# A change to a kernel

A Trainium2 kernel in raw Bass. Each change is traced through the code before it is run; then its result is given, and at the end why.

## The inputs

From the reference program:

~~~python
kernel_name = 'mk_adaln_d1_jaxref_r8_a5ae19'
~~~

The reference program's inputs, by name, type and shape:

~~~text
L0_attn_x: float32 [2, 1024, 128]
L0_attn_in_proj_f: float32 [512, 128]
L0_attn_conv_w_f: float32 [256, 4]
L0_attn_conv_b_f: float32 [256]
L0_attn_x_proj_f: float32 [96, 256]
L0_attn_dt_w_f: float32 [256, 64]
L0_attn_dt_b_f: float32 [256]
L0_attn_A_log_f: float32 [256, 16]
L0_attn_D_f: float32 [256]
L0_attn_out_proj_f: float32 [128, 256]
L0_attn_in_proj_b: float32 [512, 128]
L0_attn_conv_w_b: float32 [256, 4]
L0_attn_conv_b_b: float32 [256]
L0_attn_x_proj_b: float32 [96, 256]
L0_attn_dt_w_b: float32 [256, 64]
L0_attn_dt_b_b: float32 [256]
L0_attn_A_log_b: float32 [256, 16]
L0_attn_D_b: float32 [256]
L0_attn_out_proj_b: float32 [128, 256]
L0_attn_ln_w: float32 [128]
L0_attn_ln_b: float32 [128]
L0_ffn_Wg: float32 [8, 128]
L0_ffn_W1: float32 [8, 128, 512]
L0_ffn_b1: float32 [8, 512]
L0_ffn_W2: float32 [8, 512, 128]
L0_ffn_b2: float32 [8, 128]
L0_c: float32 [2, 128]
L0_wmod: float32 [128, 768]
~~~

## The kernel

This version passes the check below. Parts that the changes do not touch are left out, as marked.

~~~python
import numpy as np
import concourse.bass as bass
from concourse import mybir
from contextlib import ExitStack
NB, L, D = 2, 1024, 128
DI, DS, DC, DR = 256, 16, 4, 64
E, TOPK, F = 8, 64, 512
P = 128
NH = DI // P
NBLK = L // P
CH = 512
NCH = L // CH
BPC = CH // P
XD = DR + 2 * DS
NU = 2 * NB
NG = NU * DS
# ... lines 17 to 21 left out
NBIAS = 2 * NH
WPARTS = [("a_log", 2 * NH * DS), ("dskip", 2 * NH),
          ("in_x", 2 * DI), ("in_z", 2 * DI), ("xproj", 2 * NH * XD), ("outproj", 2 * NH * D),
          ("wg", E), ("b1", E * FC), ("b2", E), ("bias", 2 * NBIAS), ("convc", 2 * NH * DC)]
WAT, WCOLS = {}, 0
for _name, _n in WPARTS:
    WAT[_name] = WCOLS
# ... lines 29 to 35 stand in the diff
POW_AT = (9, 15)
NORM_ITEM_AT = {("LT", 0): 0, ("LT", 1): 1, ("LG", 0): 3, ("ST", 0): 7, ("ST", 1): 8, ("PT", 0): 31}
SOFTMAX_AT, CHOOSE_AT, SLOTS_AT = 6, 10, 28
CHOOSE_STEPS = [t for t in range(CHOOSE_AT, SLOTS_AT) if t % 9 != 0]
assert len(CHOOSE_STEPS) == 2 * (TOPK // 8)
def parts_of(kind):
    return 4 if kind == "X" else 2
def schedule():
    parts = [[] for _ in range(NT)]
    for u in range(NU):
        items = []
        if u + 1 < NU:
            items += [("X", 0, u + 1)]
            items += [(k, j, u - 1) for k, j in LAST_ITEMS] if u > 0 else [("Z", j, u) for j in range(4)]
            items += [("X", j, u + 1) for j in range(1, 4)]
            items += [("B", 0, u + 1), ("B", 1, u + 1), ("BT", 0, u + 1)]
            items += [("DT", j, u + 1) for j in range(4)] + [("Z", j, u + 1) for j in range(4)]
            items += [("DU", j, u + 1) for j in range(4)]
        at = NH * DS * u
        for it in items:
            for p in range(0, parts_of(it[0]), 2):
                parts[at] += [(it, p), (it, p + 1)]
                at += 1
        assert at <= NH * DS * (u + 1) - 2
    at = NH * DS * (NU - 1)
    for (k, j), t in NORM_ITEM_AT.items():
        parts[at + t] += [((k, j, 0), 0), ((k, j, 0), 1)]
    for k, j in LAST_ITEMS:
        t = min(t for t in range(3, NH * DS) if not parts[at + t])
        parts[at + t] += [((k, j, NU - 2), 0), ((k, j, NU - 2), 1)]
    ends = [[it for it, p in row if p == parts_of(it[0]) - 1] for row in parts]
# ... lines 67 to 69 left out
GATES_AT, ADD_LN_AT = 9, (11, 13)
ORDER = [(k, j, 0) for k, j in FIRST_ITEMS]
ORDER += [it for it in ENDS if it is not None]
NLAST = len(ORDER)
ORDER += [(k, j, NU - 1) for k, j in LAST_ITEMS] + [(k, j, 1) for k, j in NORM_ITEMS]
# ... lines 75 to 81 stand in the diff
    u, t = divmod(e, DS * NH)
    if u + 1 == NU or t not in (SP_AT + 1, SP_AT + 2):
        return None
    return t - SP_AT - 1
def build_block(nc, x_d, mod_d, wpack_d, bcast_d, dtw_d, w1_d, w2_d, crow_d, out_d):
# ... lines 87 to 91 left out
    with ctx:
        def sb(name, shape):
            return ctx.enter_context(nc.sbuf_tensor(name, shape, fp32))
        def pb(name, shape):
            return ctx.enter_context(nc.psum_tensor(name, shape, fp32))
        def sem(name):
            return ctx.enter_context(nc.semaphore(name))
        x = sb("x", [P, NB, NBLK, D])
        acc = sb("acc", [P, NB, NBLK, D])
        hT = sb("hT", [P, NB, L + 2 * PAD])
        wp = sb("wp", [P, WCOLS])
        bias3 = ctx.enter_context(nc.sbuf_tensor("bias3", [3, 2, NH, P], mybir.dt.bfloat16))
        ones3 = ctx.enter_context(nc.sbuf_tensor("ones3", [3, 1], mybir.dt.bfloat16))
        part16 = ctx.enter_context(nc.sbuf_tensor("part16", [P, 2, NBIAS], mybir.dt.bfloat16))
        part32 = sb("part32", [P, NBIAS, 3])
        lnv = sb("lnv", [P, 2, D])
        dtw = sb("dtw", [DR, 2, DI])
# ... lines 109 to 112 left out
        duT = [area2[:, p, 0] for p in range(2)]
        gz = [area2[:, p, 1] for p in range(2)]
        bT = sb("bT", [P, 2, NBLK, DS])
# ... lines 116 to 119 left out
        dBuT = sb("dBuT", [P, 2, NBLK, DI])
# ... lines 121 to 127 left out
        Aneg = sb("Aneg", [P, 2, NH, DS])
# ... lines 129 to 133 left out
        g0 = sb("g0", [P, NB, D])
        g1 = sb("g1", [P, NB, D])
# ... lines 136 to 141 left out
        dBu = [pb(f"dBu{i}", [P, CH]) for i in range(3)]
        pro = pb("pro", [P, CH])
        def bank(it):
            n = NUMBER[it]
            if n >= NLAST:
                return [pro, dBu[1]][(n - NLAST) % 2]
            if n < NFIRST:
                return [pro, yT[:, 0, 0:BPC], yT[:, 0, BPC:NBLK], yT[:, 1, 0:BPC], yT[:, 1, BPC:NBLK]][n % 5]
            return pro
        def flat(b):
            return b[:, :] if len(b.shape) == 2 else b.rearrange("p n t -> p (n t)")
        def wait_x(eng, half, c, u):
            if u == 0:
# ... lines 155 to 161 stand in the diff
        s_v = sem("ln_and_dt_weights_loaded")
        s_c = sem("consts_ready")
        xvar_ready = sem("xvar_ready")
        xrstd_ready = sem("xrstd_ready")
        tanhc_ready = sem("tanhc_ready")
# ... lines 167 to 169 left out
        gab_ready = sem("gab_ready")
        modt_ready = sem("modt_ready")
        xn_ready = sem("xn_ready")
        xn_turned = sem("xn_turned")
        ht_ready = sem("ht_ready")
        parts_ready = sem("bias_parts_ready")
        parts_turned = sem("bias_parts_turned")
        xh_ready = sem("first_projection_ready")
        acc0_ready = sem("first_tap_ready")
        taps_ready = sem("first_taps_ready")
# ... lines 180 to 185 stand in the diff
        gab_kept = sem("gab_kept")
        pro_ready = sem("pro_ready")
        item_act = sem("item_act")
        item_dve = sem("item_dve")
        tanh_ready = sem("tanh_ready")
# ... lines 191 to 203 left out
        dve_step = sem("dve_step")
# ... lines 205 to 243 left out
        def wait_item(eng, *it):
            if it[0] in BY_ACT:
                eng.wait_ge(item_act, count_of(it, BY_ACT))
            else:
                eng.wait_ge(item_dve, count_of(it, BY_DVE))
        def chunks(u):
            return range(NCH) if u % 2 == 0 else range(NCH - 1, -1, -1)
        def wait_delta(eng, half, u):
            if u == 0:
                wait_item(eng, "DT", half * NCH + NCH - 1, 0)
# ... lines 254 to 263 left out
        gtemp = acc[:, 1, 0:3 * NB, :].rearrange("p n d -> p (n d)").rearrange("p (i s) -> p i s", i=3)
# ... lines 265 to 268 left out
        modp = area3[:, 4, 0:NB + 6 * D]
        cT, wmod = modp[:, 0:NB], modp[:, NB:NB + 6 * D]
# ... lines 271 to 276 left out
        w1s = dBuT[:, :, :, :].rearrange("p a b c -> p (a b c)").rearrange("p (e f) -> p e f", e=E)
# ... lines 278 to 300 left out
        gcol = sb("gcol", [P, NB, NPAIR])
        gtmp = th[:, 3 * P:3 * P + NB * NPAIR * E].rearrange("p (b q e) -> p b q e", b=NB, q=NPAIR)
        top8 = sb("top8", [E, TOPK // 8, 8])
        block = ctx.enter_context(nc.Block())
# ... lines 305 to 320 stand in the diff
                    wait_item(sp, "B", 1, u)
                    sp.dma_start(crow_d[u], xdbl[DR + DS:XD, :]).then_inc(c_stored, 16)
                    sp.wait_ge(c_stored, 16 * (u + 1))
                if g >= 3:
                    sp.wait_ge(hc_done, NH * (g - 2))
                if g == NG - DS // 2:
                    wait_item(sp, "X", 3, NU - 1)
                    sp.wait_ge(var_ready, 2)
                    wait_item(sp, "LG", 0, 0)
                    for dst, lo, hi in ((w2a, 0, 4), (w2b, 4, 6), (w2c, 6, 8)):
                        sp.dma_start(dst, w2_d[lo:hi].rearrange("e (c p) h -> p e c h", p=P)).then_inc(s_w2, 16)
                sp.dma_start(Cb[:, g % 3, :], crow_d[u, s:s + 1, :].partition_broadcast(P)).then_inc(cb_ready[g % 3], 16)
            sp.wait_ge(dbu_ready, NCH * NT)
            sp.dma_start(w1s, w1_d.rearrange("e h f -> h e f")).then_inc(s_w1, 16)
            for b in range(NB):
                for c in range(NCH):
                    ns = slice(c * BPC, (c + 1) * BPC)
                    sp.wait_ge(x2_ready, NCH * b + c + 1)
                    sp.dma_start(out_d[b].rearrange("(n p) d -> p n d", p=P)[:, ns, :], x[:, b, ns, :]).then_inc(s_out, 16)
            sp.wait_ge(s_out, 16 * NB * NCH)
        @block.gpsimd
        def _(g_):
# ... lines 343 to 364 left out
            def pool_du(half, u):
                _, _, par = unit(u)
                wait_delta(g_, half, u)
                for c in range(NCH):
                    wait_item(g_, "X", half * NCH + c, u)
                g_.tensor_tensor(du[:, half, :], delta[par][:, half, :], xc[par][:, half, :],
                                 ALU.mult).then_inc(du_ready, 1)
# ... lines 372 to 377 left out
            for e in range(NT):
                g = e // NH
                if product_at(e) is not None:
                    pool_du(product_at(e), e // (DS * NH) + 1)
                if e == NT - 1:
                    break
                g_.wait_ge(scan_done, NCH * (e + 1))
# ... lines 385 to 387 left out
                g_.tensor_tensor(hc[:, e % 3, :], hs[:, e % 3, :], Cb[:, g % 3, :], ALU.mult).then_inc(hc_done, 1)
                if e - NH * DS * (NU - 2) in POW_AT:
                    rstd_pow(0)
                if e == NH * DS * (NU - 1) + 2:
# ... lines 392 to 396 left out
        def _(act):
# ... lines 398 to 407 left out
            act.wait_ge(modt_ready, 1)
            act.wait_ge(s_c, 10)
            def modulate(b):
                act.wait_ge(xn_turned, b + 1)
                for c in range(NCH):
                    src = yT[:, 0, c * BPC:(c + 1) * BPC].rearrange("p n t -> p (n t)") if b == 0 else dBu[1 + c][:, :]
                    last = nc.scalar.activation(hT[:, b, PAD + c * CH:PAD + (c + 1) * CH], src, ACT.Identity,
                                                bias=modT[:, 0, b:b + 1], scale=modT[:, 1, b:b + 1])
                last.then_inc(ht_ready, 1)
            modulate(0)
            def item_a(kind, j, u):
                b, dr, par = unit(u)
# ... lines 420 to 426 stand in the diff
                elif kind == "B":
                    if u > 0:
                        act.wait_ge(c_stored, 16 * u)
                    nc.scalar.activation(xdbl[:, j * CH:(j + 1) * CH], src[0:XD, :], ACT.Copy).then_inc(item_act, 1)
                elif kind == "DT":
                    dst, func = (delta[par], ACT.Softplus) if u == 0 else (pre, ACT.Identity)
                    nc.scalar.activation(dst[:, half, c * CH:(c + 1) * CH], src, func,
                                         bias=dtb(dr, half)).then_inc(item_act, 1)
                elif kind == "DU":
                    nc.scalar.activation(duT[par][:, c * BPC:(c + 1) * BPC, half * P:(half + 1) * P],
                                         src.rearrange("p (n d) -> p n d", n=BPC), ACT.Copy).then_inc(item_act, 1)
                elif kind == "LT":
                    nc.scalar.activation(lnT[:, u, j * CH:(j + 1) * CH], src, ACT.Identity, bias=modT[:, 3, u:u + 1],
                                         scale=modT[:, 4, u:u + 1]).then_inc(item_act, 1)
                elif kind == "YT":
                    nc.scalar.activation(yg[:, half, c * CH:(c + 1) * CH], src, ACT.Copy).then_inc(item_act, 1)
            def softplus(u):
                _, _, par = unit(u)
                wait_item(act, "DT", NH * NCH - 1, u)
                for half in range(NH):
                    nc.scalar.activation(delta[par][:, half, :], pre[:, half, :], ACT.Softplus).then_inc(delta_ready, 1)
            def exp_tile(e):
                u, s, half = e // (DS * NH), e // NH % DS, e % NH
                _, dr, par = unit(u)
                if s == 0:
                    wait_delta(act, half, u)
                if e >= 3:
                    act.wait_ge(scan_done, NCH * (e - 2))
                nc.scalar.activation(dA[:, e % 3, :], delta[par][:, half, :], ACT.Exp,
                                     scale=Aneg[:, dr, half, s:s + 1]).then_inc(da_ready, 1)
            def scale_block(g, n):
                u, s = divmod(g, DS)
                _, _, par = unit(u)
                return nc.scalar.activation(dBuT[:, g % 2, n, :], duT[par][:, n, :], ACT.Copy,
                                            scale=bT[:, par, n, s:s + 1])
            def scale_blocks(g, ns):
# ... lines 463 to 474 stand in the diff
                rs = slice(b * NBLK, (b + 1) * NBLK)
                nc.scalar.activation(lg[:, rs, :], lg[:, rs, :], ACT.Exp).then_inc(exp_ready, 1)
            act.wait_ge(scaled_ready, 1)
            for half in range(NH):
# ... lines 479 to 496 stand in the diff
                if e + 1 < NT:
                    exp_tile(e + 1)
                first = g + 1 < NG and (g + 1) % DS == 0
                if half == 0:
                    if g + 1 < NG:
                        scale_blocks(g + 1, low if first else high)
                else:
                    if first:
                        scale_blocks(g + 1, high)
                    if g + 2 < NG and (g + 2) % DS != 0:
                        scale_blocks(g + 2, low)
                if e and ENDS[e - 1] is not None:
                    item_a(*ENDS[e - 1])
                if e % (DS * NH) == SP_AT and g // DS + 1 < NU:
                    softplus(g // DS + 1)
                if e == NH * DS * (NU - 1) + SOFTMAX_AT - 1:
# ... lines 513 to 515 left out
            def gathered_tokens(b):
                act.wait_ge(gathered, b + 1)
                nc.scalar.activation(exT[:, b, :], dBu[0][:, :], ACT.Identity,
# ... lines 519 to 522 left out
            def keep_turned(b, m):
                q, c = divmod(m, NCH)
                act.wait_ge(turned, b * 2 * NPAIR + m + 1)
                nc.scalar.activation(onehotT[:, b, q, c * BPC:(c + 1) * BPC, :], yT[:, 1, c * BPC:(c + 1) * BPC],
                                     ACT.Copy).then_inc(kept_act, 1)
# ... lines 528 to 548 left out
            def keep_eo(b, q):
                act.wait_ge(gcol_ready, 1)
                act.wait_ge(eo_turned, b * NPAIR + q + 1)
                nc.scalar.activation(eo[:, b, q, :], down_bank(q)[:, P:2 * P], ACT.Copy,
# ... lines 553 to 570 left out
        def _(dve):
            cnt = [0]
            def step(ins):
                cnt[0] += 1
                ins.then_inc(dve_step, 1)
                dve.wait_ge(dve_step, cnt[0])
# ... lines 577 to 583 stand in the diff
                for n in rows:
                    last = nc.vector.bn_aggr(mv[:, n, :], st[:, n, :])
                step(last)
                nc.vector.tensor_scalar(rstd[:, rs], mv[:, rs, 1], EPS, None, ALU.add).then_inc(xvar_ready, 1)
            def x_norm(b):
                dve.wait_ge(xrstd_ready, b + 1)
                for n in range(NBLK):
                    r = b * NBLK + n
                    last = nc.vector.tensor_scalar(acc[:, b, n, :], x[:, b, n, :], mv[:, r, 0:1], rstd[:, r:r + 1],
                                                   ALU.subtract, ALU.mult)
                last.then_inc(xn_ready, 1)
            x_stats(0)
            dve.wait_ge(s_m, 16)
            dve.wait_ge(tanhc_ready, 1)
            step(nc.vector.tensor_scalar(scT[:, 1, :], cT, 0.5, None, ALU.mult))
            step(nc.vector.scalar_tensor_tensor(scT[:, 2, :], scT[:, 0, :], 1.0, scT[:, 1, :], ALU.add, ALU.mult))
# ... lines 600 to 602 left out
            x_norm(0)
            dve.wait_ge(s_w, 16)
            nc.vector.tensor_scalar(convc, convc, 0.5, None, ALU.mult)
            step(nc.vector.tensor_scalar(biasc, biasc, 0.5, None, ALU.mult))
            dve.wait_ge(mod_ready, 1)
            step(nc.vector.tensor_copy(modT[:, :, :], pro[:, 0:6 * NB].rearrange("p (j b) -> p j b", j=6)))
            nc.vector.tensor_scalar(modT[:, 1, :], modT[:, 1, :], 1.0, None, ALU.add)
            nc.vector.tensor_scalar(modT[:, 4, :], modT[:, 4, :], 1.0, None, ALU.add).then_inc(modt_ready, 1)
            nc.vector.tensor_copy(part16[:, 0, :], biasc).then_inc(scaled_ready, 1)
            def first_taps(half):
                dve.wait_ge(acc0_ready, half + 1)
                for k in range(DC - 2, -1, -1):
                    back = DC - 1 - k
                    ins = nc.vector.scalar_tensor_tensor(xc[0][:, half, back:L], xh(half)[:, 0:L - back],
                                                         convc[:, 0, half, k:k + 1], xc[0][:, half, back:L],
                                                         ALU.mult, ALU.add)
# ... lines 619 to 622 left out
            def first_x(half):
                dve.wait_ge(th0_ready, half + 1)
                nc.vector.scalar_tensor_tensor(xc[0][:, half, :], th0[half], 1.0, xc[0][:, half, :],
                                               ALU.add, ALU.mult).then_inc(x0_ready, 1)
            def first_du(half):
                wait_delta(dve, half, 0)
                nc.vector.tensor_tensor(du[:, half, :], delta[0][:, half, :], xc[0][:, half, :],
                                        ALU.mult).then_inc(du_ready, 1)
            def bias_parts():
                step(nc.vector.tensor_copy(part32[:, :, 0], part16[:, 0, :]))
                step(nc.vector.tensor_tensor(part32[:, :, 2], biasc, part32[:, :, 0], ALU.subtract))
                step(nc.vector.tensor_copy(part16[:, 1, :], part32[:, :, 2]))
# ... lines 635 to 640 stand in the diff
                    for k in range(DC):
# ... lines 642 to 650 stand in the diff
                nc.vector.tensor_scalar(Aneg[:, :, :, :], Aneg[:, :, :, :], -1.0, None, ALU.mult)
                dve.wait_ge(s_c, 10)
                for dr in range(2):
                    for half in range(NH):
                        at = WAT["dskip"] + dr * NH + half
                        last = nc.vector.tensor_scalar(dskip[:, dr, half, :], ident[:, :], wp[:, at:at + 1], None, ALU.mult)
                last.then_inc(others_ready, 1)
            def clamp_gate(out, g, sign, size):
                step(nc.vector.tensor_scalar(sign, g, 0.0, 2.0, ALU.is_ge, ALU.mult))
                step(nc.vector.scalar_tensor_tensor(size, g, -1.0, g, ALU.mult, ALU.max))
                step(nc.vector.tensor_scalar(size, size, 0.25, None, ALU.max))
                step(nc.vector.scalar_tensor_tensor(out, sign, -1.0, size, ALU.add, ALU.mult))
            def gates():
                dve.wait_ge(gab_kept, 1)
                clamp_gate(gtemp[:, 0, :], gtemp[:, 0, :], gtemp[:, 1, :], gtemp[:, 2, :])
                dve.wait_ge(s_v, 32)
                for b in range(NB):
                    ga = gtemp[:, 0, b * D:(b + 1) * D]
                    nc.vector.tensor_tensor(g1[:, b, :], ga, lnw, ALU.mult)
                    step(nc.vector.tensor_tensor(g0[:, b, :], ga, lnb, ALU.mult))
                clamp_gate(modT[:, 5, :], modT[:, 5, :], scT[:, 0, :], scT[:, 1, :])
                for b in range(NB):
                    nc.vector.tensor_scalar(b2g[:, b, :], w("b2"), modT[:, 5, b:b + 1], None, ALU.mult)
            def add_ln_b(b):
                step(nc.vector.tensor_tensor(x[:, b], x[:, b], g0[:, b:b + 1, :].to_broadcast([P, NBLK, D]), ALU.add))
            def item_v(kind, j, u):
                b, dr, par = unit(u)
                it = (kind, j, u)
                src = flat(bank(it))
                half, c = divmod(j, NCH)
                if kind == "X":
                    dve.wait_ge(tanh_ready, count_of(it, ("X", "Z")))
                    nc.vector.scalar_tensor_tensor(xc[par][:, half, c * CH:(c + 1) * CH], th[:, :], 1.0, src,
                                                   ALU.add, ALU.mult).then_inc(item_dve, 1)
                elif kind == "Z":
# ... lines 686 to 691 stand in the diff
                                          src[:, 0:NBLK * 2 * DS].rearrange("p (n s) -> p n s", n=NBLK)[:, :, 0:DS]
                                          ).then_inc(item_dve, 1)
                elif kind == "LG":
                    rs = slice(u * NBLK, (u + 1) * NBLK)
                    logits = src[:, 0:NBLK * E].rearrange("p (r e) -> p r e", e=E)
                    dve.wait_ge(pro_ready, NUMBER[it] + 1)
                    step(nc.vector.tensor_reduce(lmax[:, rs], logits, AX.X, ALU.max))
                    nc.vector.tensor_tensor(lg[:, rs, :], logits, lmax[:, rs].unsqueeze(2).to_broadcast([P, NBLK, E]),
                                            ALU.subtract).then_inc(item_dve, 1)
                elif kind == "ST":
                    dve.wait_ge(pro_ready, NUMBER[it] + 1)
                    nc.vector.tensor_copy(smT[:, j * CH:(j + 1) * CH], src[0:E, :]).then_inc(item_dve, 1)
                elif kind == "PT":
                    dve.wait_ge(pro_ready, NUMBER[it] + 1)
                    nc.vector.tensor_copy(posT[:, u].rearrange("p n e -> p (n e)"), src[:, 0:NBLK * E]).then_inc(item_dve, 1)
                elif kind == "O":
                    dst = acc[:, b, j * BPC:(j + 1) * BPC, :].rearrange("p n d -> p (n d)")
                    dve.wait_ge(pro_ready, NUMBER[it] + 1)
                    if dr == 0:
                        nc.vector.tensor_copy(dst, src).then_inc(item_dve, 1)
                    else:
                        nc.vector.tensor_tensor(dst, src, dst, ALU.add).then_inc(item_dve, 1)
            def norm_stage(b, stage):
                rows = range(b * NBLK, (b + 1) * NBLK)
                rs = slice(b * NBLK, (b + 1) * NBLK)
                src = acc if stage < 5 else x
                if stage == 0:
                    wait_item(dve, "O", 1, 2 * b + 1)
                if stage in (0, 5):
                    for n in rows:
                        last = nc.vector.bn_stats(st[:, n, :], src[:, b, n % NBLK, :])
                    step(last)
                elif stage in (1, 6):
# ... lines 725 to 728 left out
                elif stage in (2, 7):
# ... lines 730 to 745 left out
            def scan_chunk(e, i):
# ... lines 747 to 756 left out
                if u % 2 == 0:
                    init = hs[:, e % 3, lo - 1:lo] if i else 0.0
                    nc.vector.tensor_tensor_scan(hs[:, e % 3, lo:hi], dA[:, e % 3, lo:hi], dBu[q % 3][:, :],
                                                 init, ALU.mult, ALU.add).then_inc(scan_done, 1)
                else:
                    init = hs[:, e % 3, hi:hi + 1] if i else 0.0
                    nc.vector.tensor_tensor_scan(hs[:, e % 3, lo:hi][:, ::-1], dA[:, e % 3, lo:hi][:, ::-1],
                                                 dBu[q % 3][:, ::-1], init, ALU.mult, ALU.add).then_inc(scan_done, 1)
            def gate(u, half):
                _, _, par = unit(u)
                dve.wait_ge(yacc_done, NH * DS * (u + 1) - (NH - 1 - half))
                wait_item(dve, "Z", 3, u)
                at = gz[par][:, :, half * P:(half + 1) * P]
                nc.vector.tensor_tensor(at, yT[:, half], at, ALU.mult).then_inc(gate_done, 1)
            def softmax(b):
# ... lines 772 to 775 left out
                nc.vector.tensor_tensor(sm[:, b], lg[:, rs, :], lsum[:, rs].unsqueeze(2).to_broadcast([P, NBLK, E]),
                                        ALU.mult).then_inc(sm_ready, 1)
            def choose(b, k):
                r, marking = divmod(k, 2)
                src = smT if r == 0 else smW[b]
                if k == 0:
                    wait_item(dve, "ST", 1, b)
                if not marking:
                    step(nc.vector.max(top8[:, r, :], src))
                else:
                    step(nc.vector.match_replace(smW[b], top8[:, r, :], src, -1.0))
            def slots(b, stage):
                if stage == 0:
                    step(nc.vector.tensor_scalar(smT, smW[b], 0.0, None, ALU.is_lt))
                elif stage == 1:
                    dve.wait_ge(ones_ready, b + 1)
                    step(nc.vector.tensor_tensor_scan(smW[b], onesr[b], smT, 0.0, ALU.mult, ALU.add))
                else:
                    nc.vector.tensor_tensor(smW[b], smW[b], smT, ALU.mult).then_inc(pos_ready, 1)
            def build_onehot(b, ns):
                wait_item(dve, "PT", 0, b)
# ... lines 797 to 801 left out
            def slots_shift(b):
                slogits = dBu[0][:, 0:NPAIR * E].rearrange("p (q e) -> p q e", e=E)
                dve.wait_ge(slogits_ready, b + 1)
                step(nc.vector.tensor_reduce(smax[:, b], slogits, AX.X, ALU.max))
                nc.vector.tensor_tensor(slg[:, b], slogits, smax[:, b].unsqueeze(2).to_broadcast([P, NPAIR, E]),
                                        ALU.subtract).then_inc(slots_shifted, 1)
            def slots_weights(b):
                dve.wait_ge(slots_exp, b + 1)
                step(nc.vector.tensor_reduce(smax[:, b], slg[:, b], AX.X, ALU.add))
                step(nc.vector.reciprocal(smax[:, b], smax[:, b]))
                step(nc.vector.tensor_tensor(gtmp[:, b], slg[:, b], emask[:, :, :], ALU.mult))
                step(nc.vector.tensor_reduce(gcol[:, b], gtmp[:, b], AX.X, ALU.add))
                ins = nc.vector.tensor_tensor(gcol[:, b], gcol[:, b], smax[:, b], ALU.mult)
                if b == 0:
                    ins.then_inc(gcol_ready, 1)
                else:
                    step(ins)
            def add_experts(b):
                for c in range(NCH):
# ... lines 821 to 841 stand in the diff
                scan_chunk(e, 0)
                if u > 0 and e % (NH * DS) in (1, 2):
                    gate(u - 1, e % (NH * DS) - 1)
                if e and ENDS[e - 1] is not None:
                    item_v(*ENDS[e - 1])
# ... lines 847 to 851 left out
                if e - NH * DS * (NU - 2) in NORM_AT:
                    norm_stage(0, NORM_AT[e - NH * DS * (NU - 2)])
                if u == NU - 1:
                    t = e % (NH * DS)
                    if t == SOFTMAX_AT:
                        softmax(0)
                    elif t in CHOOSE_STEPS:
                        choose(0, CHOOSE_STEPS.index(t))
                    elif SLOTS_AT <= t < SLOTS_AT + 3:
                        slots(0, t - SLOTS_AT)
            def last_product():
# ... lines 863 to 865 left out
                dve.wait_ge(scan_done, NCH * NT)
                nc.vector.tensor_tensor(hc[:, e % 3, :], hs[:, e % 3, :], Cb[:, (NG - 1) % 3, :],
                                        ALU.mult).then_inc(last_hc, 1)
            def shifted_norm(b):
                rows = range(b * NBLK, (b + 1) * NBLK)
                for r in rows:
                    last = nc.vector.scalar_tensor_tensor(acc[:, b, r % NBLK, :], acc[:, b, r % NBLK, :], mv[:, r, 0:1],
                                                          g1[:, b, :], ALU.subtract, ALU.mult)
                step(last)
            def add_norm(b):
                rows = range(b * NBLK, (b + 1) * NBLK)
                dve.wait_ge(rstd_ready, 2 * b + 1)
                for r in rows:
                    last = nc.vector.scalar_tensor_tensor(x[:, b, r % NBLK, :], acc[:, b, r % NBLK, :], rstd[:, r:r + 1],
                                                          x[:, b, r % NBLK, :], ALU.mult, ALU.add)
# ... lines 881 to 917 left out
            def keep_eo(b, q):
                dve.wait_ge(eo_turned, b * NPAIR + q + 1)
                nc.vector.tensor_scalar(eo[:, b, q, :], down_bank(q)[:, P:2 * P], gcol[:, b, q:q + 1], None,
                                        ALU.mult).then_inc(eo_ready, 1)
            for q in range(NPAIR):
                dve.wait_ge(turned, 2 * NPAIR + 2 * q + 2)
                nc.vector.tensor_copy(onehotT[:, 1, q, BPC:NBLK, :], yT[:, 1, BPC:NBLK]).then_inc(kept_dve, 1)
# ... lines 925 to 933 left out
        def _(pe):
            def mm(out, lhsT, rhs, start, stop):
                return nc.tensor.matmul(out, lhsT, rhs, start=start, stop=stop, skip_group_check=True)
            def turn(out, in_, start, idn=None):
                return nc.tensor.matmul(out, in_, ident[:, :] if idn is None else idn, start=start, stop=True,
                                        is_transpose=True, skip_group_check=True)
            pe.wait_ge(s_c, 10)
            pe.wait_ge(siluc_ready, 1)
            for j in range(6):
                last = mm(pro[:, NB * j:NB * (j + 1)], wmod[:, j * D:(j + 1) * D], scT[:, 2, :], True, True)
            last.then_inc(mod_ready, 1)
            def turn_xn(b):
                pe.wait_ge(xn_ready, b + 1)
                for n in range(NBLK):
                    dst = yT[:, 0, n, :] if b == 0 else dBu[1 + n // BPC][:, n % BPC * P:(n % BPC + 1) * P]
                    last = turn(dst, acc[:, b, n, :], True)
                last.then_inc(xn_turned, 1)
            turn_xn(0)
            pe.wait_ge(s_w, 16)
            pe.wait_ge(ht_ready, 1)
            for half in range(NH):
                for c in range(NCH):
                    last = mm(xh(half)[:, c * CH:(c + 1) * CH], inx[:, 0, half * P:(half + 1) * P],
                              hT[:, 0, PAD + c * CH:PAD + (c + 1) * CH], True, True)
                last.then_inc(xh_ready, 1)
            for b in range(NB):
                last = mm(dBu[0][:, b * D:(b + 1) * D], scB[:, b, :], wmod[:, 2 * D:3 * D], True, True)
# ... lines 961 to 968 stand in the diff
                b, dr, par = unit(u)
                n_it = NUMBER[it]
                dst = flat(bank(it))
                half, c = divmod(j, NCH)
                if part == 0 and n_it >= 5:
# ... lines 974 to 977 left out
                if kind == "X":
                    at = c * CH + (part if dr == 0 else 2 * PAD - part)
                    last = mm(dst, wtap[:, dr, part, half * P:(half + 1) * P], hT[:, b, at:at + CH], part == 0, False)
                    if part == DC - 1:
                        last = mm(dst, bias3[:, dr, half, :], ones3[:, 0:1].to_broadcast([3, CH]), False, True)
                elif kind == "Z":
# ... lines 984 to 990 stand in the diff
                              part == 0, part == NH - 1)
                elif kind == "BT":
                    if part == 0:
                        wait_item(pe, "B", 1, u)
                    for n in range(part * BPC, (part + 1) * BPC):
                        last = turn(dst[:, n * 2 * DS:(n + 1) * 2 * DS], xdbl[DR:XD, n * P:(n + 1) * P], True,
                                    ident[DR:XD, DR:XD])
                elif kind == "DT":
# ... lines 999 to 1005 stand in the diff
                        at = c * CH + i * P
                        last = turn(dst[:, i * P:(i + 1) * P], du[:, half, at:at + P], True)
                elif kind == "YT":
                    if part == 0:
                        pe.wait_ge(gate_done, NH * (u + 1))
                    for i in (2 * part, 2 * part + 1):
                        last = turn(dst[:, i * P:(i + 1) * P], gz[par][:, c * BPC + i, half * P:(half + 1) * P], True)
                elif kind == "LT":
                    if part == 0:
                        pe.wait_ge(lnx_ready, u + 1)
                    for i in (2 * part, 2 * part + 1):
                        last = turn(dst[:, i * P:(i + 1) * P], lnx[:, u, j * BPC + i, :], True)
                elif kind == "LG":
                    if part == 0:
                        wait_item(pe, "LT", 1, u)
                    for n in range(part * BPC, (part + 1) * BPC):
                        last = mm(dst[:, n * E:(n + 1) * E], lnT[:, u, n * P:(n + 1) * P], w("wg"), True, True)
                elif kind == "ST":
                    if part == 0:
                        pe.wait_ge(sm_ready, u + 1)
                    for i in (2 * part, 2 * part + 1):
                        last = turn(dst[0:E, i * P:(i + 1) * P], sm[:, u, j * BPC + i, :], True)
                elif kind == "PT":
                    if part == 0:
                        pe.wait_ge(pos_ready, u + 1)
                    for n in range(part * BPC, (part + 1) * BPC):
                        last = turn(dst[:, n * E:(n + 1) * E], smW[u][:, n * P:(n + 1) * P], True, ident[0:E, 0:E])
                elif kind == "O":
                    if part == 0:
                        wait_item(pe, "YT", 3, u)
                    for i in (2 * part, 2 * part + 1):
                        n = j * BPC + i
                        o = dst[:, i * D:(i + 1) * D]
                        if dr == 0:
                            turn(o, hT[:, b, PAD + n * P:PAD + (n + 1) * P], True)
# ... lines 1041 to 1043 left out
                if part == parts_of(kind) - 1:
                    last.then_inc(pro_ready, 1)
            def dbu_chunk(e, i):
                u, half = e // (DS * NH), e % NH
                g, q = e // NH, NCH * e + i
# ... lines 1049 to 1054 stand in the diff
                    last = turn(dBu[q % 3][:, k * P:(k + 1) * P],
                                dBuT[:, g % 2, c * BPC + k, half * P:(half + 1) * P], True)
                last.then_inc(dbu_ready, 1)
            def y_start(u, half):
                _, dr, par = unit(u)
                if u > 0:
                    pe.wait_ge(gate_done, NH * (u - 1) + half + 1)
                for n in range(NBLK):
                    mm(yT[:, half, n, :], xc[par][:, half, n * P:(n + 1) * P], dskip[:, dr, half, :],
                       n % BPC == 0, True)
            def y_add(e):
                half = e % NH
                if e == NT - 1:
                    pe.wait_ge(last_hc, 1)
                else:
                    pe.wait_ge(hc_done, e + 1)
# ... lines 1071 to 1086 stand in the diff
            for i in range(NCH):
                dbu_chunk(0, i)
            for e in range(NT):
                u, t = divmod(e, DS * NH)
                for i in range(NCH):
                    if e + 1 < NT:
                        dbu_chunk(e + 1, i)
                for p in PARTS[e]:
                    item_t(*p)
# ... lines 1096 to 1099 left out
            def gather(b, ns):
                for n in ns:
                    pe.wait_ge(onehot_ready, b * NBLK + n + 1)
                    last = mm(dBu[0][:, :], lnx[:, b, n, :], onehot[:, b, n, :], n == 0, n == NBLK - 1)
                if n == NBLK - 1:
                    last.then_inc(gathered, 1)
            def slot_logits(b):
                pe.wait_ge(ext_ready, b + 1)
                for q in range(NPAIR):
                    last = mm(dBu[0][:, q * E:(q + 1) * E], exT[:, b, q * P:(q + 1) * P], w("wg"), True, True)
# ... lines 1110 to 1207 left out
def kernel(**inputs):
# ... lines 1209 to 1222 left out
    dtw = np.stack(both("dt_w", lambda m: m.T), axis=1)
# ... lines 1224 to 1234 left out
~~~

## The check

Each version is built for the chip and then run in the instruction-level simulator with its race detector on. The run must end, and the outputs must be finite and agree with the reference within bounds. A version can fail by a data race, a semaphore race, a deadlock, NaN or inf, wrong values, a read of memory that it has not written, or a refusal by the build. The simulator fills memory that was never written with NaN and refuses most reads of bytes that still belong to an earlier tile.

## Change 1, to the kernel above

~~~diff
--- before.py
+++ after.py
@@ -29,7 +29,7 @@
     WCOLS += _n
 CONVW_COLS = 2 * DC * DI
 FIRST_ITEMS = ([("B", 0), ("B", 1), ("BT", 0)]
-               + [("DT", j) for j in range(4)] + [("DU", j) for j in range(4)])
+               + [("DT", j) for j in range(4)] + [("DV", 0), ("DV", 1), ("DU", 2), ("DU", 3)])
 LAST_ITEMS = [("YT", j) for j in range(4)] + [("O", j) for j in range(2)]
 NORM_ITEMS = [("LT", 0), ("LT", 1), ("LG", 0), ("ST", 0), ("ST", 1), ("PT", 0)]
 NORM_AT = {8: 0, 9: 1, 11: 2, 12: 3, 13: 4, 14: 5, 15: 6, 30: 7}
@@ -75,7 +75,7 @@
 NUMBER = {it: n for n, it in enumerate(ORDER)}
 NFIRST = len(FIRST_ITEMS)
 BY_ACT = ("B", "DT", "DU", "YT", "LT")
-BY_DVE = ("X", "Z", "BT", "O", "LG", "ST", "PT")
+BY_DVE = ("DV", "X", "Z", "BT", "O", "LG", "ST", "PT")
 def count_of(it, kinds):
     return sum(o[0] in kinds for o in ORDER[:NUMBER[it] + 1])
 def product_at(e):
@@ -155,7 +155,7 @@
                 eng.wait_ge(x0_ready, half + 1)
             else:
                 wait_item(eng, "X", half * NCH + c, u)
-        s_x = sem("x_loaded")
+        s_x = [sem(f"x{b}_loaded") for b in range(NB)]
         s_w = sem("weights_loaded")
         s_cw = sem("conv_rows_loaded")
         s_m = sem("modulation_loaded")
@@ -180,6 +180,7 @@
         th0_ready = sem("first_tanh_ready")
         x0_ready = sem("first_x_ready")
         scaled_ready = sem("scaled_bias_ready")
+        high0_ready = sem("first_high_blocks_ready")
         others_ready = sem("other_weights_ready")
         weights_ready = sem("weights_ready")
         bias_ready = sem("bias_ready")
@@ -305,16 +306,15 @@
         @block.sync
         def _(sp):
             def load_x(b):
-                sp.dma_start(x[:, b], x_d[b].rearrange("(n p) d -> p n d", p=P)).then_inc(s_x, 16)
+                sp.dma_start(x[:, b], x_d[b].rearrange("(n p) d -> p n d", p=P)).then_inc(s_x[b], 16)
             load_x(0)
             sp.dma_start(modp, mod_d).then_inc(s_m, 16)
             sp.dma_start(wp[:, :], wpack_d).then_inc(s_w, 16)
+            load_x(1)
+            sp.dma_start(dtw[:, :, :], dtw_d).then_inc(s_v, 16)
             sp.dma_start(convrow, bcast_d[0:CONVW_COLS].partition_broadcast(P)).then_inc(s_cw, 16)
             sp.dma_start(lnv[:, :, :].rearrange("p a b -> p (a b)"),
                          bcast_d[CONVW_COLS:CONVW_COLS + 2 * D].partition_broadcast(P)).then_inc(s_v, 16)
-            sp.dma_start(dtw[:, :, :], dtw_d).then_inc(s_v, 16)
-            sp.wait_ge(s_x, 16)
-            load_x(1)
             for g in range(NG):
                 u, s = divmod(g, DS)
                 if s == 0:
@@ -420,7 +420,7 @@
                 it = (kind, j, u)
                 src = flat(bank(it))
                 half, c = divmod(j, NCH)
-                if kind not in ("BT", "O", "LG", "ST", "PT"):
+                if kind not in ("DV", "BT", "O", "LG", "ST", "PT"):
                     act.wait_ge(pro_ready, NUMBER[it] + 1)
                 if kind in ("X", "Z"):
                     nc.scalar.activation(th[:, :], src, ACT.Tanh).then_inc(tanh_ready, 1)
@@ -463,12 +463,15 @@
                 u = g // DS
                 if g % DS == 0:
                     wait_item(act, "DU", 3, u)
+                if g == 0:
+                    wait_item(act, "DV", 1, 0)
+                if g % DS == 0:
                     wait_item(act, "BT", 0, u)
                 if g >= 2:
                     act.wait_ge(dbu_ready, NCH * NH * (g - 1))
                 for n in ns:
                     last = scale_block(g, n)
-                if n == NBLK - 1:
+                if n == NBLK - 1 or g == 0:
                     last.then_inc(dbut_ready, 1)
             def logits_exp(b):
                 wait_item(act, "LG", 0, b)
@@ -479,18 +482,21 @@
                 act.wait_ge(xh_ready, half + 1)
                 nc.scalar.activation(xc[0][:, half, :], xh(half), ACT.Identity, bias=biasc[:, half:half + 1],
                                      scale=convc[:, 0, half, DC - 1:DC]).then_inc(acc0_ready, 1)
+            modulate(1)
+            act.wait_ge(parts_turned, 1)
+            nc.scalar.activation(bias3[:, :, :, :].rearrange("p d h c -> p (d h c)"), pro[0:3, :],
+                                 ACT.Copy).then_inc(bias_ready, 1)
             for half in range(NH):
                 act.wait_ge(taps_ready, half + 1)
                 nc.scalar.activation(th0[half], xc[0][:, half, :], ACT.Tanh).then_inc(th0_ready, 1)
             nc.scalar.preload_act_table(ACT.Softplus)
             for k, j in FIRST_ITEMS:
-                if (k, j) == ("DU", 0):
+                if (k, j) == ("DU", 2):
                     act.wait_ge(others_ready, 1)
                     exp_tile(0)
-                    modulate(1)
                 item_a(k, j, 0)
             low, high = range(NBLK // 2), range(NBLK // 2, NBLK)
-            scale_blocks(0, range(NBLK))
+            scale_blocks(0, low)
             scale_blocks(1, low)
             for e in range(NT):
                 g, half = divmod(e, NH)
@@ -577,7 +583,7 @@
             def x_stats(b):
                 rows = range(b * NBLK, (b + 1) * NBLK)
                 rs = slice(b * NBLK, (b + 1) * NBLK)
-                dve.wait_ge(s_x, 16 * (b + 1))
+                dve.wait_ge(s_x[b], 16)
                 for n in rows:
                     last = nc.vector.bn_stats(st[:, n, :], x[:, b, n % NBLK, :])
                 step(last)
@@ -635,6 +641,16 @@
                 step(nc.vector.tensor_copy(part32[:, :, 1], part16[:, 1, :]))
                 nc.vector.tensor_tensor(part32[:, :, 2], part32[:, :, 2], part32[:, :, 1],
                                         ALU.subtract).then_inc(parts_ready, 1)
+            def keep_gate_rows():
+                dve.wait_ge(gab_ready, 1)
+                nc.vector.tensor_copy(gtemp[:, 0, :], dBu[0][:, 0:NB * D]).then_inc(gab_kept, 1)
+            def first_high_blocks():
+                wait_item(dve, "BT", 0, 0)
+                wait_item(dve, "DV", 1, 0)
+                wait_item(dve, "DU", 3, 0)
+                for n in range(NBLK // 2, NBLK):
+                    last = nc.vector.tensor_scalar(dBuT[:, 0, n, :], duT[0][:, n, :], bT[:, 0, n, 0:1], None, ALU.mult)
+                last.then_inc(high0_ready, 1)
             def tap_weights():
                 dve.wait_ge(s_cw, 16)
                 for dr in range(2):
@@ -642,9 +658,6 @@
                         last = nc.vector.scalar_tensor_tensor(wtap[:, dr, k, :], convw[:, dr, k, :], 0.5, inx[:, dr, :],
                                                               ALU.mult, ALU.mult)
                 last.then_inc(weights_ready, 1)
-                dve.wait_ge(parts_turned, 1)
-                nc.vector.tensor_copy(bias3[:, :, :, :].rearrange("p d h c -> p (d h c)"),
-                                      dBu[1][0:3, :]).then_inc(bias_ready, 1)
             def other_weights():
                 nc.vector.tensor_scalar(wz, wz, 0.5, None, ALU.mult)
                 dve.wait_ge(aexp_ready, 1)
@@ -686,6 +699,10 @@
                     dve.wait_ge(tanh_ready, count_of(it, ("X", "Z")))
                     nc.vector.scalar_tensor_tensor(gz[par][:, 2 * j:2 * j + 2, :].rearrange("p n d -> p (n d)"),
                                                    th[:, :], 1.0, src, ALU.add, ALU.mult).then_inc(item_dve, 1)
+                elif kind == "DV":
+                    dve.wait_ge(pro_ready, NUMBER[it] + 1)
+                    nc.vector.tensor_copy(duT[par][:, c * BPC:(c + 1) * BPC, half * P:(half + 1) * P],
+                                          src.rearrange("p (n d) -> p n d", n=BPC)).then_inc(item_dve, 1)
                 elif kind == "BT":
                     dve.wait_ge(pro_ready, NUMBER[it] + 1)
                     nc.vector.tensor_copy(bT[:, par, :, :],
@@ -821,21 +838,23 @@
                     dve.wait_ge(scattered, NCH * b + c + 1)
                     ns = slice(c * BPC, (c + 1) * BPC)
                     nc.vector.tensor_tensor(x[:, b, ns, :], yT[:, 0, ns, :], x[:, b, ns, :], ALU.add).then_inc(x2_ready, 1)
+            bias_parts()
+            x_stats(1)
+            x_norm(1)
             first_taps(0)
             first_taps(1)
             first_x(0)
             first_x(1)
             other_weights()
-            x_stats(1)
-            x_norm(1)
+            dve.wait_ge(xn_turned, 2)
+            keep_gate_rows()
+            tap_weights()
             item_v("BT", 0, 0)
             for half in range(NH):
                 first_du(half)
-            bias_parts()
-            tap_weights()
-            dve.wait_ge(gab_ready, 1)
-            dve.wait_ge(xn_turned, 2)
-            nc.vector.tensor_copy(gtemp[:, 0, :], dBu[0][:, 0:NB * D]).then_inc(gab_kept, 1)
+            item_v("DV", 0, 0)
+            item_v("DV", 1, 0)
+            first_high_blocks()
             for e in range(NT):
                 g, half = divmod(e, NH)
                 u, s = divmod(g, DS)
@@ -961,8 +980,9 @@
             last.then_inc(gab_ready, 1)
             def turn_parts():
                 pe.wait_ge(parts_ready, 1)
+                pe.wait_ge(modt_ready, 1)
                 for k in range(NBIAS):
-                    last = turn(dBu[1][0:3, k * P:(k + 1) * P], part32[:, k, :], True)
+                    last = turn(pro[0:3, k * P:(k + 1) * P], part32[:, k, :], True)
                 last.then_inc(parts_turned, 1)
             def item_t(it, part):
                 kind, j, u = it
@@ -984,7 +1004,9 @@
                     at = PAD + (2 * j + part) * P
                     last = mm(dst[:, part * DI:(part + 1) * DI], hT[:, b, at:at + P], wz[:, dr, :], True, True)
                 elif kind == "B":
-                    if part == 0:
+                    if u == 0:
+                        wait_x(pe, part, j, u)
+                    elif part == 0:
                         for h in range(NH):
                             wait_x(pe, h, j, u)
                     last = mm(dst[0:XD, :], xproj[:, dr, part, :], xc[par][:, part, j * CH:(j + 1) * CH],
@@ -999,7 +1021,7 @@
                     at = c * CH + part * CH // 2
                     last = mm(dst[:, part * CH // 2:(part + 1) * CH // 2], dtw[:, dr, half * P:(half + 1) * P],
                               xdbl[0:DR, at:at + CH // 2], True, True)
-                elif kind == "DU":
+                elif kind in ("DU", "DV"):
                     if part == 0:
                         pe.wait_ge(du_ready, NH * u + half + 1)
                     for i in (2 * part, 2 * part + 1):
@@ -1049,6 +1071,8 @@
                 c = chunks(u)[i]
                 if half == 0 and i == 0:
                     pe.wait_ge(dbut_ready, g + 1)
+                if e == 0 and i == 1:
+                    pe.wait_ge(high0_ready, 1)
                 if q >= 3:
                     pe.wait_ge(scan_done, q - 2)
                 for k in range(BPC):
@@ -1071,16 +1095,18 @@
                 for n in range(NBLK):
                     last = turn(yT[:, half, n, :], hc[:, e % 3, n * P:(n + 1) * P], False)
                 last.then_inc(yacc_done, 1)
-            for k, j in FIRST_ITEMS:
+            turn_parts()
+            turn_xn(1)
+            pe.wait_ge(bias_ready, 1)
+            for part in range(NH):
+                for j in range(NCH):
+                    item_t(("B", j, 0), part)
+            for k, j in FIRST_ITEMS[NCH:]:
                 if (k, j) == ("DT", 0):
                     pe.wait_ge(s_v, 32)
-                if (k, j) == ("DU", 0):
-                    turn_xn(1)
                 for part in range(parts_of(k)):
                     item_t((k, j, 0), part)
             pe.wait_ge(ht_ready, 2)
-            turn_parts()
-            pe.wait_ge(bias_ready, 1)
             pe.wait_ge(weights_ready, 1)
             pe.wait_ge(others_ready, 1)
             pe.wait_ge(gab_kept, 1)
~~~

### Trace

1. Hunks in order.
   - FIRST_ITEMS: DU 0 and DU 1 become DV 0 and DV 1. BY_DVE gains "DV".
   - `s_x` becomes one semaphore per batch, and `high0_ready` is new.
   - sync: `load_x(1)` and the dtw load move earlier, and the wait on `s_x` goes.
   - ACT: item_a skips DV. scale_blocks waits for DV 1 at g 0 and increments on any g 0 call. `modulate(1)` and the bias3 copy (from `pro`) come before the tanh. `scale_blocks(0, low)` replaces the full range.
   - DVE: `keep_gate_rows`, `first_high_blocks` and the DV branch are new. The bias3 copy leaves tap_weights. The start-up calls are reordered, `bias_parts()` first.
   - PE: turn_parts goes to `pro` after `modt_ready`. B at u 0 runs part by part. DV shares DU's transposes. dbu_chunk waits `high0_ready`. turn_parts and turn_xn(1) move to the front.

2. Item counts. ORDER starts B0, B1, BT, DT0..3, DV0, DV1, DU2, DU3, which are numbers 0 to 10. NFIRST stays 11. ACT completes B0, B1, DT0..3, DU2, DU3, so `item_act` reaches 8, which is count_of DU 3. DVE completes BT, DV0, DV1, so `item_dve` reaches 1, 2, 3, matching `item_v("BT")`, then `item_v("DV", 0, 0)` and `("DV", 1, 0)`. The DV branch waits `pro_ready` 8 and 9. The counts agree.

3. Banks of the first items. n % 5 gives B0 `pro`, B1 `yT[:, 0, 0:BPC]`, BT the next bank, and so on up to DU3 in `pro`. Reuse from n 5 rests on the left-out lines after `if part == 0 and n_it >= 5`; the diff does not alter them. B0 and B1 now interleave parts, but they sit in two banks, each started at part 0. `pro_ready` still increments for B0 and then B1, at part 1. The start flag clears a bank's bits, and here each bank has one open group.

4. `pro` before B0. The modulation matmuls fill `pro[:, 0:6 * NB]`. DVE copies it under `step`, and `modt_ready` follows two instructions later. PE waits `modt_ready` before the transposes, ACT waits `parts_turned` before reading `pro[0:3, :]`, and PE waits `bias_ready` before B. The width is NBIAS * P = 4 * 128 = 512, a full bank. Closed by `pe.wait_ge(bias_ready, 1)`.

5. x loads. Each `s_x[b]` receives one DMA of 16 and `dve.wait_ge(s_x[b], 16)` is exact. The removed sync wait separated two DMAs on a shared semaphore, and that sharing is gone. `s_v` still gets two increments and both waiters want 32, so either order meets it only when both have landed.

6. dBuT at g 0. ACT writes blocks 0..3 and increments `dbut_ready` to 1 through `or g == 0`. DVE writes blocks 4..7 and increments `high0_ready`. PE chunk (0,0) takes blocks 0..3 after dbut_ready 1, and chunk (0,1) takes 4..7 after high0_ready. For g 1, low gives no increment and high at e 0 brings it to 2. The middle case g 2 waits `dbu_ready` 4, after all reads of slot 0. DVE's reads of duT are guarded by DV 1 (its own count) and DU 3 (ACT), and bT by BT. All ordered.

7. acc[:, 1] and dBu. `x_norm(1)` writes acc[:, 1], PE turns it into dBu[1] and dBu[2], and `modulate(1)` reads them. gtemp overlays acc[:, 1, 0:6], and `dve.wait_ge(xn_turned, 2)` precedes `keep_gate_rows()`. The scan's chunks reach these banks only after PE's `ht_ready` 2 and `gab_kept`. Closed.

8. Is there a cycle? DVE runs bias_parts and x_norm(1) before the taps. PE, after its first projection and gate rows, needs `parts_ready` and `xn_ready` 2, both issued by then. ACT issues both first taps, then needs `xn_turned` 2 and `parts_turned`, then `taps_ready`. PE's B needs `bias_ready` and `x0_ready`. No printed cycle. The GpSimd lines that give `xrstd_ready` are left out, so their order cannot be read.

9. Neighbours of `bias_parts()` on DVE. The instruction issued last before the helper definitions is `nc.vector.tensor_copy(part16[:, 0, :], biasc).then_inc(scaled_ready, 1)`. It is not wrapped in `step`, so DVE does not wait for it. What follows up to the call list is definitions; the first call is now `bias_parts()`, whose first instruction is `step(nc.vector.tensor_copy(part32[:, :, 0], part16[:, 0, :]))`. It reads the very bytes just written. Does anything lie between?

10. Looking for a wait. `step` waits only after its own instruction. `bias_parts` has no wait at its head, and DVE never waits on `scaled_ready`. The last `step` before the pair is the modT copy, which precedes the part16 write. Before the change, `first_taps` came first, and its `dve.wait_ge(acc0_ready, half + 1)` depended on ACT, which issues those instructions behind `act.wait_ge(scaled_ready, 1)`; that chain ordered the write ahead of the read. Moving `bias_parts()` ahead of it removes the chain.

11. Does issue order on one queue suffice? The Trainium skill's VectorE page says the drain does not make a same-engine read-after-write safe, that a semaphore or an intervening DVE op is what removes the stale read it measured, and that the vendor's compiler treats such a pair as needing a semaphore. Here the two instructions are adjacent. The kernel itself follows that rule: each dependent pair inside `bias_parts` and `clamp_gate` goes through `step`, `last_product` waits on DVE's own `scan_done`, and the new `first_high_blocks` waits on DVE's own items. The pair on part16 is left unordered.

12. Remaining places. `tap_weights` keeps `s_cw`. The DV copies write duT half 0 while ACT's DU copies write half 1, which are disjoint. `x_norm(1)` has its stats stepped and waits `xrstd_ready`. The bias3 copy on ACT writes bf16 to SBUF from fp32 PSUM, which is legal.

13. Weighing. Banks, counts and the new split of dBuT close. The read of `part16[:, 0, :]` right behind its write, on every schedule without a wait, remains. The forecast is that the race detector reports this access first, during start-up.

Verdict before the run: it fails with a data race (chance of passing: 9 in 100).

### Result

The version failed with a data race.

~~~text
RaceCondition: Single-core race (core 0)
READ(part16) without proper synchronization with prior op WRITE(part16) which is DVE instruction #35, but this READ is only synchronized with DVE instructions through #32.
Prior Instruction I-2084 : DVE TensorCopy out=[dt.bfloat16@part16_set:[[8, 128], [1, 4]]] in=[dt.float32@wp_set+2036:[[2060, 128], [1, 4]]]  update:S[scaled_bias_ready]++1
Current Instruction I-2085 : DVE TensorCopy out=[dt.float32@part32_set:[[12, 128], [3, 4]]] in=[dt.bfloat16@part16_set:[[8, 128], [1, 4]]]  update:S[dve_step]++1
~~~

## Trying a fix

Steps 9 to 11 found this fault. Prior I-2084 is DVE instruction #35, the `part16[:, 0, :]` copy that raises `scaled_ready`; current I-2085 is the first copy in `bias_parts`, synchronized only through #32. The repair needs DVE to wait for that existing increment.

~~~diff
--- before.py
+++ after.py
@@ -636,4 +636,5 @@
                                         ALU.mult).then_inc(du_ready, 1)
             def bias_parts():
+                dve.wait_ge(scaled_ready, 1)
                 step(nc.vector.tensor_copy(part32[:, :, 0], part16[:, 0, :]))
                 step(nc.vector.tensor_tensor(part32[:, :, 2], biasc, part32[:, :, 0], ALU.subtract))
~~~

`scaled_ready` reaches 1 only when the copy into `part16[:, 0, :]` completes, so the wait orders the write before the read. The increment stands ahead of the wait on DVE and needs no other engine, so no cycle or changed count arises. The printed bank reuse, item counts and dBuT split appear ordered. The remaining risk is a second fault hidden by the first, likely in left-out overlays or in GpSimd's order for `xrstd_ready`. Chance of passing: 77 in 100.

The patched version passed the check.

The run confirms that the wait closes the reported pair and that no second fault showed in the simulator; the patched version was not run on a chip. It cures the fault: DVE now waits for the completion of the copy that wrote `part16[:, 0, :]`. The wait stands in DVE's queue, so later DVE instructions stand behind it as well, and it keeps every part of change 1. The GpSimd order behind `xrstd_ready` is still unread, though the run ended without a deadlock.

## Why change 1 failed

The rule: on DVE a read after a write is ordered only through a semaphore wait or an explicit drain, not by place in the queue. The message shows the detector applying it, and `step` in the code follows it. In the passing kernel `first_taps` ran first, and its wait on `acc0_ready` stood behind ACT's own wait on `scaled_ready`, so the write was complete by then.

On a chip (not run), the Trainium skill's VectorE page reports that, with no semaphore between two consecutive ops, a copy saw about the last 32 bf16 columns stale. All four columns here lie in that range, so a stale read is likely. The later parts subtract whatever was read, so a finite stale value may be partly compensated; how wrong the output becomes is not settled.

The trace in hindsight. Steps 9 to 11 decided it, and they hold. Step 10's remark on the last `step` before the pair agrees with the message's count.

The patched version differs from the failing one by one wait alone, so the closures of steps 2 to 8 and 12 on item counts, banks, x loads and dBuT meet no objection in the simulator; that says nothing of a chip. Step 3 on bank reuse and step 8 on `xrstd_ready` rested on left-out lines.

To carry over. When a change moves a call or removes a wait, look for the wait that used to stand between each of the call's reads and the write it depends on, also where both run on the same engine, and including a wait reached indirectly through another engine.
